# A change to a kernel

A Trainium2 kernel in Tile. Each change is traced through the code before it is run; then its result is given, and at the end why.

## The inputs

The reference program's inputs, by name, type and shape:

~~~text
x: float32 [4, 1024, 1024]
fside_BxSxS_0: float32 [4, 1024, 1024]
cond_512: float32 [4, 256]
L0_cond_w: float32 [1024]
L0_cond_u: float32 [1024]
L0_ffn_workspace: float32 [16, 1024]
L0_ffn_compete_w: float32 [16, 1024]
L0_ffn_compete_b: float32 [16]
L0_ffn_write_w: float32 [1024, 1024]
L0_ffn_write_b: float32 [1024]
L0_ffn_in_proj_w: float32 [3072, 1024]
L0_ffn_in_proj_b: float32 [3072]
L0_ffn_out_proj_w: float32 [1024, 1024]
L0_ffn_out_proj_b: float32 [1024]
L0_ffn_ig_w: float32 [1, 1024]
L0_ffn_ig_b: float32 [1]
L0_ffn_norm_pre_w: float32 [1024]
L0_ffn_norm_post_w: float32 [1024]
~~~

## The kernel

This version passes the check below. Parts that the changes do not touch are left out, as marked.

~~~python
import math
from contextlib import ExitStack
import concourse.bass as bass
import concourse.tile as tile
from concourse import mybir
from concourse.bass import ts
from concourse.masks import make_identity
from concourse._compat import with_exitstack
F32 = mybir.dt.float32
U32 = mybir.dt.uint32
AF = mybir.ActivationFunctionType
ALU = mybir.AluOpType
AX = mybir.AxisListType
PSUM = bass.MemoryType.PSUM
DRAM = bass.MemoryType.DRAM
P = 128
B, L, D = 4, 1024, 1024
S, K, NB = 16, 4, 2
H = 16
HD = D // H
NK = D // P
NT = L // P
NJ = H // 2
R = B * S
C = H * S
EPS = 1e-6
EXP_CLAMP = math.exp(30.0)
DEN_MIN = 1e-8
DEN_MAX = 3e38
GAP_MIN = 1e-9
EXP_LN_SET = 6
SCALE = 1.0 / math.sqrt(HD)
# ... lines 33 to 58 left out
):
    nc = tc.nc
    TD = cond.shape[1]
    dram = ctx.enter_context(tc.tile_pool(name="dram", bufs=1, space=DRAM))
    const = ctx.enter_context(tc.tile_pool(name="const", bufs=1))
    small = ctx.enter_context(tc.tile_pool(name="small", bufs=4))
    rows = [dram.tile([B * L, D], F32, name=f"rows{n}") for n in range(NB)]
    turned_rows = [dram.tile([NT, P, NK, P], F32, name=f"turned_rows{b}") for b in range(B)]
    pin = tc.keep_in_program_order
    def move(dst, src):
        pin(nc.sync.dma_start(dst, src))
    weights = ctx.enter_context(tc.tile_pool(name="weights", bufs=1))
    def wide(name):
        return weights.tile([P, 2, D], F32, tag="wide", bufs=9, name=name)
    def load_rows(w, n, name):
        wj = wide(name)
        move(wj, w[ts(n, 2 * P), :].rearrange("(j p) d -> p j d", p=P))
        return wj
    def load_kv(n, blk):
        j2, w = n // 2, (wk, wv)[n % 2]
        wj = wide(f"wkv{blk}_{n}")
        move(wj, w[ts(j2, 2)].rearrange("j p k c -> p j (k c)"))
        return wj.rearrange("p j (k c) -> p j k c", c=P)
    wo_next, ww_sb, wkv = [], [], []
    def load_ahead(blk, n):
        if blk == 0:
            if n < 4:
                wo_next.append(load_rows(wo, n, f"wp{n}"))
                return
            n -= 4
        if n < 4:
            ww_sb.append(load_rows(ww, n, f"ww{blk}_{n}"))
        else:
            wkv.append(load_kv(n - 4, blk))
    rc_stack = ExitStack()
    rc = rc_stack.enter_context(tc.tile_pool(name="rec_const", bufs=1))
    cond_sb = rc.tile([P, B, TD], F32, name="cond_sb")
    nc.sync.dma_start(cond_sb, cond.partition_broadcast(P))
    w_sb = rc.tile([P, NK], F32, name="w_sb")
    nc.sync.dma_start(w_sb, w_decay)
    ident = const.tile([P, P], F32, name="ident")
    make_identity(nc, ident)
    minus_half = const.tile([P, 1], F32, name="minus_half")
    nc.gpsimd.memset(minus_half, -0.5)
    logits = const.tile([P, L], F32, name="logits")
    nc.gpsimd.memset(logits, 0.0)
    first_row = const.tile([P, 1], F32, name="first_row")
    npost_bc = const.tile([P, D], F32, name="npost_bc")
    cb_col = const.tile([P, 1], F32, name="cb_col")
# ... lines 108 to 111 left out
    npre_sb = const.tile([P, NK], F32, name="npre_sb")
    nc.sync.dma_start(npre_sb, npre)
    cw_sb = const.tile([P, NK, S], F32, name="cw_sb")
# ... lines 115 to 118 left out
    bq_sb = const.tile([P, NJ], F32, name="bq_sb")
    nc.sync.dma_start(bq_sb, bq)
    kv_bias = const.tile([P, NJ, 2], F32, name="kv_bias")
# ... lines 122 to 124 left out
    def load_exp_ln():
        return nc.scalar.add_instruction(
            mybir.InstLoadActFuncSet(
                name=nc.get_next_instruction_name(),
                engine=mybir.EngineType.Activation,
                act_func_set_id=EXP_LN_SET,
            )
        )
    load_exp_ln()
    def inv_rms(total, parts, n, name):
        mean = small.tile([P, n], F32, tag=f"mean{n}", name=f"mean_{name}")
        nc.vector.tensor_scalar(mean[:parts], total, 1.0 / D, EPS, ALU.mult, ALU.add)
        r = small.tile([P, n], F32, tag=f"inv{n}", name=f"inv_{name}")
        nc.gpsimd.tensor_tensor(
            r[:parts], mean[:parts], minus_half[:parts].to_broadcast([parts, n]), ALU.pow
        )
        return r
    lhs = rc.tile([P, NK + 1, 2, S], F32, name="lhs")
# ... lines 143 to 145 left out
    spread = rc.tile([P, B, 2, S], F32, name="spread")
# ... lines 147 to 151 left out
    npost_col = const.tile([P, NK], F32, name="npost_col")
    bo_col = const.tile([P, NK], F32, name="bo_col")
    cw_pad = const.tile([P, NK, 2 * S], F32, name="cw_pad")
    nc.gpsimd.memset(cw_pad, 0.0)
    cw_next = cw_pad[:, :, :S]
    wo_cw = const.tile([P, NJ, S], F32, name="wo_cw")
    u_sb = rc.tile([P, NK], F32, name="u_sb")
    nc.sync.dma_start(u_sb, u)
    decay = rc.tile([P, B, NK], F32, name="decay")
    log_gap = rc.tile([P, B, NK], F32, name="log_gap")
    clamp_gap = rc.tile([P, B, NK], F32, name="clamp_gap")
    turn = rc.tile([P, B, NK], F32, name="turn")
    gain = rc.tile([P, B], F32, name="gain")
    half_log_gain = rc.tile([P, B], F32, name="half_log_gain")
    twice_root = rc.tile([P, B], F32, name="twice_root")
    plus_half = rc.tile([P, 1], F32, name="plus_half")
    minus_ident = rc.tile([P, P], F32, name="minus_ident")
    nc.scalar.activation(w_sb, w_sb, AF.Exp)
    nc.scalar.activation(w_sb, w_sb, AF.Exp, scale=-1.0)
    tf = rc.tile([P, B], F32, name="tf")
    nc.vector.tensor_reduce(tf, cond_sb, AX.X, ALU.add)
    nc.scalar.activation(tf, tf, AF.Exp, scale=-1.0)
    nc.vector.tensor_scalar_add(tf, tf, 1.0)
    nc.vector.reciprocal(tf, tf)
    half = rc.tile([P, B], F32, name="half")
# ... lines 177 to 187 left out
    gap = rc.tile([P, B * NK], F32, name="gap")
# ... lines 189 to 196 left out
    with tc.tile_pool(name="rec", bufs=1) as rec, tc.tile_pool(
        name="rec_ps", bufs=1, space=PSUM
    ) as rec_ps:
        columns = rec_ps.tile([P, 512], F32, name="columns")
# ... lines 201 to 203 left out
        raw = rec_ps.tile([P, L], F32, name="raw")
        def load(i):
            kf = rec.tile([P, L], F32, tag="kf", bufs=4, name=f"kf_{i}")
            move(kf, ft[i // NK, ts(i % NK, P), :])
            return kf
        HK = NK // 2
        gate = {}
        def load_gates(n):
            gate[n] = rec.tile([P, HK, L], F32, tag="gate", bufs=3, name=f"gate{n}")
            for k in range(HK):
                move(gate[n][:, k, :], xt[n // 2, ts(n % 2 * HK + k, P), :])
        def gates(n):
            pin(nc.scalar.activation(gate[n], gate[n], AF.Sigmoid))
            pin(load_exp_ln())
        def gate_of(i):
            return gate[i // HK][:, i % HK, :]
        def terms_exp(i, kf):
            b, k = i // NK, i % NK
            ek = rec.tile([P, L], F32, tag="ek", bufs=2, name=f"ek_{i}")
            pin(nc.scalar.activation(ek, kf, AF.Exp, bias=log_gap[:, b, k : k + 1]))
            return ek
        def terms(i, kf, ek):
            b, k = i // NK, i % NK
            pin(nc.gpsimd.tensor_scalar(ek, ek, clamp_gap[:, b, k : k + 1], 0.0, ALU.min, ALU.max))
            ekv = rec.tile([P, L], F32, tag="ekv", bufs=2, name=f"ekv_{i}")
            pin(nc.gpsimd.tensor_tensor(ekv, ek, kf, ALU.mult))
            return ekv
        def own_exp(i, kf):
            own = rec_ps.tile([P, L], F32, tag="own", bufs=1, name=f"own_{i}")
            pin(nc.scalar.activation(own, kf, AF.Exp, bias=u_sb[:, i % NK : i % NK + 1]))
            return own
        def scan(dst, src, i, start, back):
            dec = dec_ps[:, i // NK, i % NK : i % NK + 1].to_broadcast([P, dst.shape[1]])
            way = slice(None, None, -1) if back else slice(None)
            pin(
                nc.vector.tensor_tensor_scan(
                    dst[:, way], dec, src[:, way], start, ALU.mult, ALU.add
                )
            )
        def sums_a(i, ek, ekv):
            b, k = i // NK, i % NK
            both = rec.tile([P, 2, L], F32, tag="both", bufs=2, name=f"both_{i}")
            scan(both[:, 0, :], ek, i, 0.0, False)
            scan(both[:, 1, :], ekv, i, 0.0, False)
            edge = edge_ps[:, i % 8, :]
            pin(nc.vector.tensor_scalar_mul(edge, both[:, :, L - 1], turn[:, b, k : k + 1]))
            den = both[:, 0, :]
            scan(den, den, i, edge[:, 0:1], True)
            return both, edge
        def den_sum(both, own):
            den = both[:, 0, :]
            pin(nc.vector.scalar_tensor_tensor(den, own, EXP_CLAMP, den, ALU.min, ALU.add))
        def own_value(i, kf, own):
            ov = rec.tile([P, L], F32, tag="ov", bufs=1, name=f"ov_{i}")
            pin(nc.vector.scalar_tensor_tensor(ov, own, EXP_CLAMP, kf, ALU.min, ALU.mult))
            return ov
        def add_negated(num_ps, src, first, halves=(0, 1)):
            for h in halves:
                pin(
                    nc.tensor.matmul(
                        num_ps[:, ts(h, 512)],
                        minus_ident,
                        src[:, ts(h, 512)],
                        start=first,
                        stop=not first,
                    )
                )
        def floor(both):
            den = both[:, 0, :]
            pin(nc.gpsimd.tensor_scalar(den, den, DEN_MAX, DEN_MIN, ALU.min, ALU.max))
        def numerator(i, both, edge):
            num = both[:, 1, :]
            scan(num, num, i, edge[:, 1:2], True)
        def numerator_half(i, both, edge, h):
            num = both[:, 1, ts(h, 512)]
            scan(num, num, i, edge[:, 1:2] if h else both[:, 1, 512:513], True)
        def guess(i, both):
            quo = rec.tile([P, L], F32, tag="quo", bufs=2, name=f"quo_{i}")
            b = i // NK
            pin(nc.scalar.activation(quo, both[:, 0, :], AF.Ln))
            pin(
                nc.scalar.activation(
                    quo, quo, AF.Exp, scale=-1.0, bias=half_log_gain[:, b : b + 1]
                )
            )
            return quo
        def gated(i, both, quo):
            xk = gate_of(i)
            den = both[:, 0, :]
            pin(nc.gpsimd.tensor_tensor(den, den, quo, ALU.mult))
            pin(nc.gpsimd.tensor_tensor(xk, xk, quo, ALU.mult))
        every = slice(0, L)
        def newton(i, both, quo, num_ps, part=every):
            b = i // NK
            pin(
                nc.vector.scalar_tensor_tensor(
                    both[:, 0, part],
                    both[:, 0, part],
                    twice_root[:, b : b + 1],
                    num_ps[:, part],
                    ALU.subtract,
                    ALU.mult,
                )
            )
        def product(i, both, engine, part=every):
            xk = gate_of(i)[:, part]
            pin(engine.tensor_tensor(xk, xk, both[:, 0, part], ALU.mult))
        def square(i, quo, part=every):
            pin(nc.scalar.activation(quo[:, part], gate_of(i)[:, part], AF.Square))
        def contract(i, src, w, halves=(0, 1)):
            b, k = i // NK, i % NK
            rows_b = slice(32 * b, 32 * b + 32)
            for h in halves:
                pin(
                    nc.tensor.matmul(
                        raw[rows_b, ts(h, 512)],
                        lhs[:, w].rearrange("p h s -> p (h s)"),
                        src[:, ts(h, 512)],
                        start=(k == 0 and w == k),
                        stop=(k == NK - 1 and w == NK),
                    )
                )
        def turn_half(i, stage, h):
            xk = gate_of(i)
            ptr = rec_ps.tile([P, 4, P], F32, tag="ptr", bufs=1, name=f"ptr_{i}_{h}")
            for q in range(4):
                pin(nc.tensor.transpose(ptr[:, q, :], xk[:, ts(4 * h + q, P)], ident))
            pin(nc.scalar.copy(stage[:, 4 * h : 4 * h + 4, :], ptr))
        def staged(i):
            return rec.tile([P, NT, P], F32, tag="stage", bufs=1, name=f"stage_{i}")
        def send(i, stage):
            b, k = i // NK, i % NK
            pin(
                nc.scalar.dma_start(
                    rows[0][ts(b, L), ts(k, P)].rearrange("(t p) c -> p t c", p=P), stage
                )
            )
        def store_turned(i):
            b, k = i // NK, i % NK
            move(
                turned_rows[b][:, :, k, :].rearrange("t p c -> p t c"),
                gate_of(i).rearrange("p (t c) -> p t c", c=P),
            )
        def store(i):
            stage = staged(i)
            for h in range(2):
                turn_half(i, stage, h)
            send(i, stage)
        N = B * NK
        kf, ek, ekv, both, edge, own, quo, num_ps = {}, {}, {}, {}, {}, {}, {}, {}
# ... lines 354 to 358 left out
        ek[0] = terms_exp(0, kf[0])
        ek[1] = terms_exp(1, kf[1])
        ekv[0] = terms(0, kf[0], ek[0])
        for i in range(N):
# ... lines 363 to 377 left out
            if older:
                contract(i - 2, quo[i - 2], NK)
                store(i - 2)
            if past:
                gated(i - 1, both[i - 1], quo[i - 1])
            if i + 1 < N:
                ekv[i + 1] = terms(i + 1, kf[i + 1], ek[i + 1])
            den_sum(both[i], own[i])
            floor(both[i])
            if past:
                newton(i - 1, both[i - 1], quo[i - 1], num_ps[i - 1])
                product(i - 1, both[i - 1], nc.gpsimd)
                store_turned(i - 1)
            ov = own_value(i, kf[i], own[i])
            num_ps[i] = rec_ps.tile([P, L], F32, tag="num", bufs=1, name=f"num_{i}")
            add_negated(num_ps[i], ov, True)
            if i < N - 1:
                numerator(i, both[i], edge[i])
            else:
                for h in (1, 0):
                    numerator_half(i, both[i], edge[i], h)
            quo[i] = guess(i, both[i])
            if i + 2 < N:
                ek[i + 2] = terms_exp(i + 2, kf[i + 2])
            if past:
                square(i - 1, quo[i - 1])
                contract(i - 1, gate_of(i - 1), (i - 1) % NK)
            if i < N - 1:
                add_negated(num_ps[i], both[i][:, 1, :], False)
        i = N - 1
        gated(i, both[i], quo[i])
        for h in (1, 0):
            add_negated(num_ps[i], both[i][:, 1, :], False, (h,))
        contract(i - 1, quo[i - 1], NK)
        store(i - 1)
        for h in (1, 0):
            newton(i, both[i], quo[i], num_ps[i], ts(h, 512))
        for h in (1, 0):
            product(i, both[i], nc.vector, ts(h, 512))
            square(i, quo[i], ts(h, 512))
        store_turned(i)
        for h in (1, 0):
            contract(i, gate_of(i), NK - 1, (h,))
            contract(i, quo[i], NK, (h,))
        nc.gpsimd.tensor_tensor(
            cw_next, cw_sb, npost_col.unsqueeze(2).to_broadcast([P, NK, S]), ALU.mult
        )
        raw_sb = rec.tile([P, L], F32, tag="ek", bufs=2, name="raw_sb")
        sq = rec_ps.tile([P, L], F32, tag="own", bufs=1, name="sq")
        mean = rec.tile([P, L], F32, tag="ekv", bufs=2, name="mean_sq")
        root = rec.tile([P, L], F32, tag="ek", bufs=2, name="root")
        eps_col = rc.tile([P, 1], F32, name="eps_col")
        nc.gpsimd.memset(eps_col, EPS)
        spread_cols = spread.rearrange("p b h s -> p (b h s)")
        for h in (1, 0):
            part = ts(h, 512)
            pin(nc.vector.tensor_copy(raw_sb[:, part], raw[:, part]))
            pin(nc.tensor.matmul(sq[:, part], spread_cols, raw_sb[:, part], start=True, stop=True))
            if h == 1:
                stage = staged(i)
                turn_half(i, stage, 0)
        for h in (1, 0):
            part = ts(h, 512)
            pin(
                nc.scalar.activation(root[:, part], sq[:, part], AF.Ln, scale=1.0 / D, bias=eps_col)
            )
            pin(nc.scalar.activation(root[:, part], root[:, part], AF.Exp, scale=-0.5))
            pin(
                nc.vector.tensor_scalar(
                    mean[:, part], sq[:, part], -0.5 / D, -0.5 * EPS, ALU.mult, ALU.add
                )
            )
        turn_half(i, stage, 1)
        send(i, stage)
        for h in (1, 0):
            part = ts(h, 512)
            pin(nc.vector.tensor_tensor(mean[:, part], mean[:, part], root[:, part], ALU.mult))
            pin(nc.vector.tensor_tensor(mean[:, part], mean[:, part], root[:, part], ALU.mult))
            pin(
                nc.vector.scalar_tensor_tensor(
                    root[:, part], mean[:, part], 1.5, root[:, part], ALU.add, ALU.mult
                )
            )
            pin(nc.vector.tensor_tensor(logits[:, part], root[:, part], raw_sb[:, part], ALU.mult))
    rc_stack.close()
    keep = ctx.enter_context(tc.tile_pool(name="keep", bufs=1))
    slots = keep.tile([R, D], F32, name="slots")
    score_bias = keep.tile([P, B, C + S], F32, name="score_bias")
    nc.gpsimd.memset(score_bias[:, :, C:], 0.0)
    bias_rows = keep.tile([P, D], F32, name="bias_rows")
    nc.gpsimd.memset(bias_rows, 0.0)
    stack = keep.tile([P, S], F32, name="stack")
    nc.vector.tensor_reduce(
        stack, ident.rearrange("p (q e) -> p e q", q=4)[:, :S, :], AX.X, ALU.add
    )
    work = ctx.enter_context(tc.tile_pool(name="work", bufs=1))
    wps = ctx.enter_context(tc.tile_pool(name="work_ps", bufs=1, space=PSUM))
    def row(name, parts=P):
        return work.tile([parts, D], F32, tag="row", bufs=5, name=name)
    def trow(name, parts=P):
        return work.tile([parts, D], F32, tag="trow", bufs=3, name=name)
    def fat(name):
        return work.tile([P, D], F32, tag="fat", bufs=2, name=name)
    def half_row(name):
        return work.tile([P, 2 * C + S], F32, tag="half", bufs=2, name=name)[:, : D // 2]
    def bank(tag, name, bufs=2):
        return wps.tile([P, 512], F32, tag=tag, bufs=bufs, name=name)
    def turned(name):
        return wps.tile([P, 4, P], F32, tag="tr", bufs=2, name=name)
    def turn_output_weights(wot, groups):
        for n in groups:
            jb, h = n // 2, n % 2
            pt = turned(f"pwt{jb}_{h}")
            for q in range(4):
                pin(
                    nc.tensor.transpose(
                        pt[:, q, :], wo_next[jb // 2][:, jb % 2, ts(4 * h + q, P)], ident
                    )
                )
            pin(nc.scalar.copy(wot[:, 4 * h : 4 * h + 4, ts(jb, P)], pt))
    def project(wot, sums, n):
        acc = bank("psc", f"acc{n}")
        for o in (0, 2, 4, 6, 1, 3, 5, 7):
            pin(
                nc.tensor.matmul(
                    acc[ts(o // 2, 2 * S), :],
                    cw_pad[:, o, :],
                    wot[:, o, ts(n, 512)],
                    start=(o % 2 == 0),
                    stop=(o % 2 == 1),
                )
            )
        pin(nc.scalar.copy(sums[:, ts(n, 512)], acc))
    def finish_projection(sums):
        pc = bank("aux", "pc", 1)
        for jb in range(NJ):
            pin(
                nc.tensor.matmul(
                    pc[:, ts(jb, S)], sums[:, ts(jb, P)], stack, start=True, stop=True
                )
            )
        pin(nc.scalar.copy(wo_cw.rearrange("p j s -> p (j s)"), pc[:, :P]))
    def write_slots(blk, begin_loads, begin):
        def small_tile(shape, name, dtype=F32):
            return small.tile(shape, dtype, tag=name, bufs=1, name=f"{name}{blk}")
        first, last = blk == 0, blk == NB - 1
        wb_bc = row(f"wb_bc{blk}", R)
        move(wb_bc, wb.partition_broadcast(R))
        if first:
            wot = work.tile([P, B, NK, C + S], F32, tag="km", name="wot")
            wot = wot.rearrange("p b k c -> p (b k c)")[:, : NK * D]
            wot = wot.rearrange("p (o f) -> p o f", f=D)
            sums = fat("sums")
            turn_output_weights(wot, range(8))
        if first:
            pin(nc.vector.tensor_scalar_add(logits, logits, cb_col))
        best = small_tile([P, 8], "best")
        pin(nc.vector.max(best, logits))
        where = small_tile([P, 8], "where", U32)
        pin(nc.vector.max_index(where, best, logits))
        at = small_tile([P, K], "at", U32)
        pin(nc.vector.tensor_scalar_add(at, where[:, :K], first_row))
        neg = small_tile([P, 1], "neg")
        pin(nc.vector.tensor_scalar_mul(neg, best[:, 0:1], -1.0))
        wgt = small_tile([P, K], "wgt")
        den = small_tile([P, 1], "wgt_den")
        pin(nc.scalar.activation(wgt, best[:, :K], AF.Exp, bias=neg, accum_out=den))
        pin(nc.vector.reciprocal(den, den))
        pin(nc.vector.tensor_scalar_mul(wgt, wgt, den))
        got = []
        for k in range(K):
            got.append((trow if k < 3 else row)(f"got{blk}_{k}"))
            nc.gpsimd.indirect_dma_start(
                out=got[k],
                out_offset=None,
                in_=rows[blk][:],
                in_offset=bass.IndirectOffsetOnAxis(ap=at[:, k : k + 1], axis=0),
            )
        if first:
            project(wot, sums, 0)
            turn_output_weights(wot, range(8, 16))
            project(wot, sums, 1)
            pb = bank("aux", "pboc", 1)
            for k in range(NK):
                pin(
                    nc.tensor.matmul(
                        pb[:, :S],
                        bo_col[:, k : k + 1].to_broadcast([P, P]),
                        cw_next[:, k],
                        start=(k == 0),
                        stop=(k == NK - 1),
                    )
                )
            bo_cw = small_tile([P, S], "bo_cw")
            nc.gpsimd.memset(bo_cw, 0.0)
            pin(nc.scalar.copy(bo_cw[:S, :], pb[:S, :S]))
            for n in range(1, 5):
                wkv.append(load_kv(n, blk))
        pin(nc.vector.tensor_add(slots, slots, wb_bc))
        mix = row(f"mix{blk}")
        for k in range(K):
            if k == 0:
                pin(nc.vector.tensor_scalar_mul(mix, got[k], wgt[:, 0:1]))
            else:
                pin(
                    nc.vector.scalar_tensor_tensor(
                        mix, got[k], wgt[:, k : k + 1], mix, ALU.mult, ALU.add
                    )
                )
# ... lines 587 to 617 left out
        for h in range(2):
# ... lines 619 to 624 left out
            pin(
                nc.vector.tensor_tensor(
                    slots_t[:, part],
                    pt.rearrange("p (k r) -> p k r", r=R),
                    npost_col[:, part].unsqueeze(2).to_broadcast([P, 4, R]),
                    ALU.mult,
                )
            )
        junk = row(f"junk{blk}", R)
        total = small_tile([R, 1], "slot_total")
        pin(nc.scalar.activation(junk, slots, AF.Square, accum_out=total))
        if first:
            finish_projection(sums)
        mean = small_tile([R, 1], "slot_mean")
        pin(nc.vector.tensor_scalar(mean, total, 1.0 / D, EPS, ALU.mult, ALU.add))
        inv = small_tile([R, 1], "slot_inv")
        pin(nc.gpsimd.tensor_tensor(inv, mean, minus_half[:R], ALU.pow))
        inv_kv = small_tile([P, 1], "inv_kv")
        pin(nc.vector.tensor_scalar_mul(inv_kv[:R], inv, SCALE))
        pin(nc.vector.tensor_copy(inv_kv[R:], inv))
        pkv = [bank("psc", f"pkv{blk}_{g}") for g in range(2)]
        kv = row(f"kv{blk}")
        diag = [
            fat(f"diag{blk}_{v}").rearrange("p (j b h s) -> p j b h s", b=B, h=2, s=S)
            for v in range(2)
        ]
# ... lines 651 to 664 left out
        def kv_copy(g):
            dst = kv[:, ts(g, 512)]
            if g == 0:
                pin(nc.vector.tensor_scalar_mul(dst, pkv[g], inv_kv))
            else:
                pin(nc.scalar.mul(dst, pkv[g], inv_kv))
# ... lines 671 to 704 left out
        km = work.tile([P, B, NK, C + S], F32, tag="km", name=f"km{blk}")
# ... lines 706 to 709 left out
        for g in range(2):
# ... lines 711 to 743 left out
            pin(
                nc.vector.tensor_copy(
                    score_bias[:, :, ts(g, P)].rearrange("p b (j c) -> p b j c", c=2 * S),
                    pb.rearrange("p (j b c) -> p b j c", b=B, c=2 * S),
                )
            )
        begin(km)
        if not last:
            pin(
                nc.vector.scalar_tensor_tensor(
                    slots, slots, inv, npost_bc[:R, :], ALU.mult, ALU.mult
                )
            )
        vm = [work.tile([P, 2, D], F32, tag=f"vm{b}", name=f"vm{blk}_{b}") for b in range(B)]
        vmc = work.tile([P, B, 2, S], F32, tag="vmc", name=f"vmc{blk}")
        for b in range(B):
            for c in range(2):
                for h in range(2):
                    pm = bank("po", f"pv{blk}_{b}_{c}_{h}")
                    for q in range(4):
                        j = 4 * c + q
                        pin(
                            nc.tensor.matmul(
                                pm[ts(q, 2 * S), :],
                                values[:, j, ts(b, 2 * S)],
# ... lines 769 to 801 left out
    def attention(blk):
        last = blk == NB - 1
        N = B * NT
        junk = logits if last else fat(f"junk{blk}")
        y, xin, xt_g, psc, two, inv, lgs = {}, {}, {}, {}, {}, {}, {}
        lg_ps, maps = {}, {}
        def load(g):
            r = slice(g * P, (g + 1) * P)
            y[g] = row(f"y{blk}_{g}")
            move(y[g], rows[blk][r, :])
            if not last:
                xt_g[g] = trow(f"xt{g}").rearrange("p (k c) -> p k c", c=P)
                move(xt_g[g], turned_rows[g // NT][g % NT])
        def turn_rows(g):
            xt_g[g] = trow(f"xt{blk}_{g}").rearrange("p (k c) -> p k c", c=P)
            for h in range(2):
                ptr = turned(f"ptr{g}_{h}")
                for q in range(4):
                    pin(nc.tensor.transpose(ptr[:, q, :], y[g][:, ts(4 * h + q, P)], ident))
                dst = xt_g[g][:, 4 * h : 4 * h + 4, :]
                pin(nc.vector.tensor_copy(dst, ptr) if h == 0 else nc.scalar.copy(dst, ptr))
        def scores(g):
            n = C if last else C + S
            psc[g] = bank("psc", f"psc{blk}_{g}")
            for k in range(NK):
                pin(
                    nc.tensor.matmul(
                        psc[g][:, :n],
                        xt_g[g][:, k, :],
                        maps["km"][:, g // NT, k, :n],
                        start=(k == 0),
                        stop=(k == NK - 1),
                    )
                )
        def softmax(g):
            n = f"{blk}_{g}"
            two[g] = work.tile([P, 2 * C + S], F32, tag="half", bufs=2, name=f"e{n}")
            e = two[g][:, :C]
            w = C if last else C + S
            pin(nc.vector.tensor_add(two[g][:, :w], psc[g][:, :w], score_bias[:, g // NT, :w]))
            e3 = e.rearrange("p (h s) -> p h s", s=S)
            mx = small.tile([P, H], F32, tag="mx", name=f"mx{n}")
            pin(nc.vector.tensor_reduce(mx, e3, AX.X, ALU.max))
            pin(
                nc.vector.tensor_tensor(
                    e3, e3, mx.unsqueeze(2).to_broadcast([P, H, S]), ALU.subtract
                )
            )
            pin(nc.scalar.activation(e, e, AF.Exp))
        def softmax_sum(g):
            n = f"{blk}_{g}"
            e = two[g][:, :C]
            e3 = e.rearrange("p (h s) -> p h s", s=S)
            den = small.tile([P, H], F32, tag="den", name=f"den{n}")
            pin(nc.vector.tensor_reduce(den, e3, AX.X, ALU.add))
            pin(nc.vector.reciprocal(den, den))
            pin(
                nc.gpsimd.tensor_tensor(
                    e3, e3, den.unsqueeze(2).to_broadcast([P, H, S]), ALU.mult
                )
            )
        def turn_weights(g):
            if last:
                pet = bank(("aux", "lg")[g % 2], f"pet{blk}_{g}", 1)[:, :C]
            else:
                pet = turned(f"pet{blk}_{g}").rearrange("p q c -> p (q c)")[:, :C]
            pet = pet.rearrange("p (q c) -> p q c", c=P)
            for h in range(2):
                pin(nc.tensor.transpose(pet[:, h, :], two[g][:, ts(h, P)], ident))
            pin(nc.scalar.copy(two[g][:, C + S :].rearrange("p (h t) -> p h t", h=2), pet))
        def output(g):
            b = g // NT
            vm = maps["vm"][b]
            et = two[g][:, C + S :]
            for h in range(2):
                po = bank("po", f"po{blk}_{g}_{h}")
                for c in range(2):
                    pin(
                        nc.tensor.matmul(
                            po,
                            et[:, ts(c, P)],
                            vm[:, c, ts(h, 512)],
                            start=(c == 0),
                            stop=(c == 1),
                        )
                    )
                half = y[g][:, ts(h, 512)]
                pin(nc.vector.tensor_add(half, po, half))
            if last:
                return
            pc = bank("aux", f"poc{g}", 1)[:, :S]
            for c in range(2):
                pin(
                    nc.tensor.matmul(
                        pc,
                        et[:, ts(c, P)],
                        maps["vmc"][:, b, c, :],
                        start=(c == 0),
                        stop=(c == 1),
                    )
                )
            lgs[g] = small.tile([P, S], F32, tag="lgs", name=f"lgs{g}")
            pin(nc.vector.tensor_add(lgs[g], pc, two[g][:, C : C + S]))
        def square_sum(src, name):
            total = small.tile([P, 1], F32, tag="total", name=f"total_{name}")
            pin(nc.scalar.activation(junk, src, AF.Square, accum_out=total))
            return total
        def inverse_root(total, name):
            mean = small.tile([P, 1], F32, tag="mean", name=f"mean_{name}")
            pin(nc.vector.tensor_scalar(mean, total, 1.0 / D, EPS, ALU.mult, ALU.add))
            r = small.tile([P, 1], F32, tag="inv", bufs=6, name=f"inv{name}")
            pin(nc.gpsimd.tensor_tensor(r, mean, minus_half, ALU.pow))
            return r
        def norm(g, total):
            inv[g] = inverse_root(total, f"{blk}_{g}")
            pin(nc.vector.scalar_tensor_tensor(y[g], y[g], inv[g], npost_bc, ALU.mult, ALU.mult))
            if not last:
                move(rows[blk + 1][g * P : (g + 1) * P, :], y[g])
        def next_logits(g, r):
            pin(
                nc.vector.scalar_tensor_tensor(
                    lgs[g], lgs[g], inv[g], r.to_broadcast([P, S]), ALU.mult, ALU.mult
                )
            )
        def turn_logits(g):
            b, t = g // NT, g % NT
            part = slice(32 * b, 32 * b + S)
            if t % 4 == 0:
                lg_ps[b, t // 4] = bank("lg", f"lg{g}", 1)
            lg = lg_ps[b, t // 4]
            pin(nc.tensor.transpose(lg[:S, ts(t % 4, P)], lgs[g], ident))
            if t % 4 == 3:
                pin(
                    nc.scalar.activation(
                        logits[part, ts(t // 4, 512)], lg[:S, :], AF.Identity, bias=cb_col[:S]
                    )
                )
        def begin_loads():
            for g in range(3):
                load(g)
        def begin(km):
            maps["km"] = km
            if last:
                turn_rows(0)
            scores(0)
            softmax(0)
            softmax_sum(0)
            if last:
                turn_rows(1)
        def run(vm, vmc):
            maps["vm"], maps["vmc"] = vm, vmc
            turn_weights(0)
            for g in range(N + 1):
                here, next_, past = g < N, g + 1 < N, g > 0
                if g + 3 < N:
                    load(g + 3)
                if here and last:
                    xin[g] = fat(f"xin{g}")
                    move(xin[g], x[g // NT, ts(g % NT, P), :])
                if not last and 4 <= g < 4 + 2 * 9 and g % 2 == 0:
                    load_ahead(blk + 1, (g - 4) // 2)
                if past and not last:
                    total_n = square_sum(y[g - 1], f"n{g - 1}")
                if next_:
                    scores(g + 1)
                    softmax(g + 1)
                if past and not last:
                    inv_n = inverse_root(total_n, f"n{g - 1}")
                if next_:
                    softmax_sum(g + 1)
                if past and last:
                    pin(nc.gpsimd.tensor_add(y[g - 1], y[g - 1], xin[g - 1]))
                    move(out[(g - 1) // NT, ts((g - 1) % NT, P), :], y[g - 1])
                if next_ and past and not last:
                    next_logits(g - 1, inv_n)
                if here:
                    output(g)
                if past and not last:
                    if not next_:
                        next_logits(g - 1, inv_n)
                    turn_logits(g - 1)
                if last and g + 2 < N:
                    turn_rows(g + 2)
                if next_:
                    turn_weights(g + 1)
                if here:
                    total = square_sum(y[g], f"{blk}_{g}")
                    norm(g, total)
        return begin_loads, begin, run
    for b in range(B):
        move(slots[ts(b, S), :], space)
    for blk in range(NB):
        begin_loads, begin, run = attention(blk)
        run(*write_slots(blk, begin_loads, begin))
def kernel(**inputs):
# ... lines 997 to 1030 left out
    for name, v in laid.items():
        v = _np.ascontiguousarray(v)
        arrays[f"in_{name}_dram"] = v
        args.append(
            nc.dram_tensor(
# ... lines 1036 to 1038 left out
    args.append(nc.dram_tensor("out_0_dram", (B, L, D), _mybir.dt.float32, kind="ExternalOutput").ap())
# ... lines 1040 to 1044 left out
~~~

## The check

Each version is built for the chip and then run in the instruction-level simulator with its race detector on. The run must end, and the outputs must be finite and agree with the reference within bounds. A version can fail by a data race, a semaphore race, a deadlock, NaN or inf, wrong values, a read of memory that it has not written, or a refusal by the build. The simulator fills memory that was never written with NaN and refuses most reads of bytes that still belong to an earlier tile. Tile gives a tile its slot at its first write; tiles of one tag take their slots in the order in which the code first writes them, while other ready work may be reordered; a deadlock over slots is found when the kernel is built. The race detector takes semaphore waits and drains, with what follows from them, as order. Queue order serves between TensorE's matmuls and transposes, except in the row-tile case below; on another engine it does not order a compute instruction's write after an earlier compute instruction's read, whatever the distance. It also counts as data races, when nothing orders them, two engines on one PSUM bank and 32-partition quadrant, reads included; two matmuls from different row tiles of one tiling mode into one bank and quadrant; and two Pool instructions in which different Q7 cores both read or both write the same 16 partitions, the cores being counted from each operand's start partition. A wait on an engine's compute instruction covers its earlier compute instructions. Most reads of SBUF or PSUM bytes last written under another tensor's name are refused, padding included.

## Change 1, to the kernel above

~~~diff
--- before.py
+++ after.py
@@ -277,27 +277,32 @@
         def numerator_half(i, both, edge, h):
             num = both[:, 1, ts(h, 512)]
             scan(num, num, i, edge[:, 1:2] if h else both[:, 1, 512:513], True)
-        def guess(i, both):
+        every = slice(0, L)
+        def guess(i, both, parts=(every,)):
             quo = rec.tile([P, L], F32, tag="quo", bufs=2, name=f"quo_{i}")
             b = i // NK
-            pin(nc.scalar.activation(quo, both[:, 0, :], AF.Ln))
-            pin(
-                nc.scalar.activation(
-                    quo, quo, AF.Exp, scale=-1.0, bias=half_log_gain[:, b : b + 1]
-                )
-            )
+            for part in parts:
+                pin(nc.scalar.activation(quo[:, part], both[:, 0, part], AF.Ln))
+                pin(
+                    nc.scalar.activation(
+                        quo[:, part],
+                        quo[:, part],
+                        AF.Exp,
+                        scale=-1.0,
+                        bias=half_log_gain[:, b : b + 1],
+                    )
+                )
             return quo
-        def gated(i, both, quo):
-            xk = gate_of(i)
-            den = both[:, 0, :]
-            pin(nc.gpsimd.tensor_tensor(den, den, quo, ALU.mult))
-            pin(nc.gpsimd.tensor_tensor(xk, xk, quo, ALU.mult))
-        every = slice(0, L)
-        def newton(i, both, quo, num_ps, part=every):
+        def gated(i, both, quo, part=every):
+            xk = gate_of(i)[:, part]
+            den = both[:, 0, part]
+            pin(nc.gpsimd.tensor_tensor(den, den, quo[:, part], ALU.mult))
+            pin(nc.gpsimd.tensor_tensor(xk, xk, quo[:, part], ALU.mult))
+        def newton(i, both, quo, num_ps, part=every, out=None):
             b = i // NK
             pin(
                 nc.vector.scalar_tensor_tensor(
-                    both[:, 0, part],
+                    both[:, 0, part] if out is None else out[:, part],
                     both[:, 0, part],
                     twice_root[:, b : b + 1],
                     num_ps[:, part],
@@ -305,9 +310,9 @@
                     ALU.mult,
                 )
             )
-        def product(i, both, engine, part=every):
+        def product(i, factor, engine, part=every):
             xk = gate_of(i)[:, part]
-            pin(engine.tensor_tensor(xk, xk, both[:, 0, part], ALU.mult))
+            pin(engine.tensor_tensor(xk, xk, factor[:, part], ALU.mult))
         def square(i, quo, part=every):
             pin(nc.scalar.activation(quo[:, part], gate_of(i)[:, part], AF.Square))
         def contract(i, src, w, halves=(0, 1)):
@@ -386,79 +391,87 @@
             floor(both[i])
             if past:
                 newton(i - 1, both[i - 1], quo[i - 1], num_ps[i - 1])
-                product(i - 1, both[i - 1], nc.gpsimd)
+                product(i - 1, both[i - 1][:, 0, :], nc.gpsimd)
                 store_turned(i - 1)
             ov = own_value(i, kf[i], own[i])
             num_ps[i] = rec_ps.tile([P, L], F32, tag="num", bufs=1, name=f"num_{i}")
             add_negated(num_ps[i], ov, True)
-            if i < N - 1:
-                numerator(i, both[i], edge[i])
-            else:
-                for h in (1, 0):
-                    numerator_half(i, both[i], edge[i], h)
+            if i == N - 1:
+                break
+            numerator(i, both[i], edge[i])
             quo[i] = guess(i, both[i])
             if i + 2 < N:
                 ek[i + 2] = terms_exp(i + 2, kf[i + 2])
             if past:
                 square(i - 1, quo[i - 1])
                 contract(i - 1, gate_of(i - 1), (i - 1) % NK)
-            if i < N - 1:
-                add_negated(num_ps[i], both[i][:, 1, :], False)
+            add_negated(num_ps[i], both[i][:, 1, :], False)
         i = N - 1
-        gated(i, both[i], quo[i])
-        for h in (1, 0):
-            add_negated(num_ps[i], both[i][:, 1, :], False, (h,))
-        contract(i - 1, quo[i - 1], NK)
-        store(i - 1)
-        for h in (1, 0):
-            newton(i, both[i], quo[i], num_ps[i], ts(h, 512))
-        for h in (1, 0):
-            product(i, both[i], nc.vector, ts(h, 512))
-            square(i, quo[i], ts(h, 512))
-        store_turned(i)
-        for h in (1, 0):
-            contract(i, gate_of(i), NK - 1, (h,))
-            contract(i, quo[i], NK, (h,))
+        halves = [(h, ts(h, 512)) for h in (1, 0)]
+        raw_sb = rec.tile([P, L], F32, tag="ov", bufs=1, name="raw_sb")
+        sq = rec_ps.tile([P, L], F32, tag="own", bufs=1, name="sq")
+        eps_col = rc.tile([P, 1], F32, name="eps_col")
+        nc.gpsimd.memset(eps_col, EPS)
+        spread_cols = spread.rearrange("p b h s -> p (b h s)")
         nc.gpsimd.tensor_tensor(
             cw_next, cw_sb, npost_col.unsqueeze(2).to_broadcast([P, NK, S]), ALU.mult
         )
-        raw_sb = rec.tile([P, L], F32, tag="ek", bufs=2, name="raw_sb")
-        sq = rec_ps.tile([P, L], F32, tag="own", bufs=1, name="sq")
-        mean = rec.tile([P, L], F32, tag="ekv", bufs=2, name="mean_sq")
-        root = rec.tile([P, L], F32, tag="ek", bufs=2, name="root")
-        eps_col = rc.tile([P, 1], F32, name="eps_col")
-        nc.gpsimd.memset(eps_col, EPS)
-        spread_cols = spread.rearrange("p b h s -> p (b h s)")
-        for h in (1, 0):
-            part = ts(h, 512)
+        quo[i] = guess(i, both[i], [part for _, part in halves])
+        square(i - 1, quo[i - 1])
+        for h, part in halves:
+            numerator_half(i, both[i], edge[i], h)
+            gated(i, both[i], quo[i], part)
+            add_negated(num_ps[i], both[i][:, 1, :], False, (h,))
+        for h, part in halves:
+            newton(i, both[i], quo[i], num_ps[i], part, num_ps[i])
+            product(i, num_ps[i], nc.vector, part)
+            square(i, quo[i], part)
+        def spread_squares(h, part):
             pin(nc.vector.tensor_copy(raw_sb[:, part], raw[:, part]))
             pin(nc.tensor.matmul(sq[:, part], spread_cols, raw_sb[:, part], start=True, stop=True))
-            if h == 1:
-                stage = staged(i)
-                turn_half(i, stage, 0)
-        for h in (1, 0):
-            part = ts(h, 512)
+        for h, part in halves:
+            contract(i - 1, gate_of(i - 1), NK - 2, (h,))
+            if h == 0:
+                spread_squares(*halves[0])
+            contract(i - 1, quo[i - 1], NK, (h,))
+            contract(i, gate_of(i), NK - 1, (h,))
+            contract(i, quo[i], NK, (h,))
+        store_turned(i)
+        root = rec.tile([P, L], F32, tag="quo", bufs=2, name="root")
+        square_root = rec.tile([P, L], F32, tag="ekv", bufs=2, name="square_root")
+        def norm_root(part):
             pin(
                 nc.scalar.activation(root[:, part], sq[:, part], AF.Ln, scale=1.0 / D, bias=eps_col)
             )
             pin(nc.scalar.activation(root[:, part], root[:, part], AF.Exp, scale=-0.5))
-            pin(
-                nc.vector.tensor_scalar(
-                    mean[:, part], sq[:, part], -0.5 / D, -0.5 * EPS, ALU.mult, ALU.add
-                )
-            )
-        turn_half(i, stage, 1)
-        send(i, stage)
-        for h in (1, 0):
-            part = ts(h, 512)
-            pin(nc.vector.tensor_tensor(mean[:, part], mean[:, part], root[:, part], ALU.mult))
-            pin(nc.vector.tensor_tensor(mean[:, part], mean[:, part], root[:, part], ALU.mult))
+            pin(nc.scalar.activation(square_root[:, part], root[:, part], AF.Square))
+        def norm_logits(part):
+            t = square_root[:, part]
+            pin(nc.vector.scalar_tensor_tensor(t, sq[:, part], EPS * D, t, ALU.add, ALU.mult))
             pin(
                 nc.vector.scalar_tensor_tensor(
-                    root[:, part], mean[:, part], 1.5, root[:, part], ALU.add, ALU.mult
-                )
-            )
-            pin(nc.vector.tensor_tensor(logits[:, part], root[:, part], raw_sb[:, part], ALU.mult))
+                    t, t, -3.0 * D, root[:, part], ALU.add, ALU.mult
+                )
+            )
+            pin(
+                nc.vector.scalar_tensor_tensor(
+                    t, t, -0.5 / D, raw[:, part], ALU.mult, ALU.mult
+                )
+            )
+            pin(nc.vector.tensor_scalar_add(logits[:, part], t, cb_col))
+        norm_root(halves[0][1])
+        spread_squares(*halves[1])
+        norm_logits(halves[0][1])
+        norm_root(halves[1][1])
+        norm_logits(halves[1][1])
+        turn = rec_ps.tile([P, NT, P], F32, tag="num", bufs=1, name="turn")
+        for t in range(NT):
+            pin(nc.tensor.transpose(turn[:, t, :], gate_of(i - 1)[:, ts(t, P)], ident))
+        stage = staged(i - 1)
+        for h in range(2):
+            pin(nc.scalar.copy(stage[:, 4 * h : 4 * h + 4, :], turn[:, 4 * h : 4 * h + 4, :]))
+        send(i - 1, stage)
+        store(i)
     rc_stack.close()
     keep = ctx.enter_context(tc.tile_pool(name="keep", bufs=1))
     slots = keep.tile([R, D], F32, name="slots")
@@ -472,6 +485,9 @@
     )
     work = ctx.enter_context(tc.tile_pool(name="work", bufs=1))
     wps = ctx.enter_context(tc.tile_pool(name="work_ps", bufs=1, space=PSUM))
+    wot = work.tile([P, B, NK, C + S], F32, tag="km", name="wot")
+    wot = wot.rearrange("p b k c -> p (b k c)")[:, : NK * D]
+    wot = wot.rearrange("p (o f) -> p o f", f=D)
     def row(name, parts=P):
         return work.tile([parts, D], F32, tag="row", bufs=5, name=name)
     def trow(name, parts=P):
@@ -524,13 +540,8 @@
         wb_bc = row(f"wb_bc{blk}", R)
         move(wb_bc, wb.partition_broadcast(R))
         if first:
-            wot = work.tile([P, B, NK, C + S], F32, tag="km", name="wot")
-            wot = wot.rearrange("p b k c -> p (b k c)")[:, : NK * D]
-            wot = wot.rearrange("p (o f) -> p o f", f=D)
             sums = fat("sums")
             turn_output_weights(wot, range(8))
-        if first:
-            pin(nc.vector.tensor_scalar_add(logits, logits, cb_col))
         best = small_tile([P, 8], "best")
         pin(nc.vector.max(best, logits))
         where = small_tile([P, 8], "where", U32)
@@ -557,20 +568,6 @@
             project(wot, sums, 0)
             turn_output_weights(wot, range(8, 16))
             project(wot, sums, 1)
-            pb = bank("aux", "pboc", 1)
-            for k in range(NK):
-                pin(
-                    nc.tensor.matmul(
-                        pb[:, :S],
-                        bo_col[:, k : k + 1].to_broadcast([P, P]),
-                        cw_next[:, k],
-                        start=(k == 0),
-                        stop=(k == NK - 1),
-                    )
-                )
-            bo_cw = small_tile([P, S], "bo_cw")
-            nc.gpsimd.memset(bo_cw, 0.0)
-            pin(nc.scalar.copy(bo_cw[:S, :], pb[:S, :S]))
             for n in range(1, 5):
                 wkv.append(load_kv(n, blk))
         pin(nc.vector.tensor_add(slots, slots, wb_bc))
@@ -633,8 +630,6 @@
         junk = row(f"junk{blk}", R)
         total = small_tile([R, 1], "slot_total")
         pin(nc.scalar.activation(junk, slots, AF.Square, accum_out=total))
-        if first:
-            finish_projection(sums)
         mean = small_tile([R, 1], "slot_mean")
         pin(nc.vector.tensor_scalar(mean, total, 1.0 / D, EPS, ALU.mult, ALU.add))
         inv = small_tile([R, 1], "slot_inv")
@@ -758,6 +753,22 @@
         vmc = work.tile([P, B, 2, S], F32, tag="vmc", name=f"vmc{blk}")
         for b in range(B):
             for c in range(2):
+                if first and b == 0 and c == 1:
+                    finish_projection(sums)
+                    pb = bank("aux", "pboc", 1)
+                    for k in range(NK):
+                        pin(
+                            nc.tensor.matmul(
+                                pb[:, :S],
+                                bo_col[:, k : k + 1].to_broadcast([P, P]),
+                                cw_next[:, k],
+                                start=(k == 0),
+                                stop=(k == NK - 1),
+                            )
+                        )
+                    bo_cw = small_tile([P, S], "bo_cw")
+                    nc.gpsimd.memset(bo_cw, 0.0)
+                    pin(nc.scalar.copy(bo_cw[:S, :], pb[:S, :S]))
                 for h in range(2):
                     pm = bank("po", f"pv{blk}_{b}_{c}_{h}")
                     for q in range(4):
@@ -813,13 +824,15 @@
                 xt_g[g] = trow(f"xt{g}").rearrange("p (k c) -> p k c", c=P)
                 move(xt_g[g], turned_rows[g // NT][g % NT])
         def turn_rows(g):
+            ptr = [turned(f"ptr{g}_{h}") for h in range(2)]
+            for h in range(2):
+                for q in range(4):
+                    pin(nc.tensor.transpose(ptr[h][:, q, :], y[g][:, ts(4 * h + q, P)], ident))
             xt_g[g] = trow(f"xt{blk}_{g}").rearrange("p (k c) -> p k c", c=P)
-            for h in range(2):
-                ptr = turned(f"ptr{g}_{h}")
-                for q in range(4):
-                    pin(nc.tensor.transpose(ptr[:, q, :], y[g][:, ts(4 * h + q, P)], ident))
-                dst = xt_g[g][:, 4 * h : 4 * h + 4, :]
-                pin(nc.vector.tensor_copy(dst, ptr) if h == 0 else nc.scalar.copy(dst, ptr))
+            return [
+                lambda h=h: pin(nc.scalar.copy(xt_g[g][:, 4 * h : 4 * h + 4, :], ptr[h]))
+                for h in range(2)
+            ]
         def scores(g):
             n = C if last else C + S
             psc[g] = bank("psc", f"psc{blk}_{g}")
@@ -912,11 +925,34 @@
             r = small.tile([P, 1], F32, tag="inv", bufs=6, name=f"inv{name}")
             pin(nc.gpsimd.tensor_tensor(r, mean, minus_half, ALU.pow))
             return r
-        def norm(g, total):
-            inv[g] = inverse_root(total, f"{blk}_{g}")
+        def norm(g):
+            inv[g] = inverse_root(square_sum(y[g], f"{blk}_{g}"), f"{blk}_{g}")
             pin(nc.vector.scalar_tensor_tensor(y[g], y[g], inv[g], npost_bc, ALU.mult, ALU.mult))
             if not last:
                 move(rows[blk + 1][g * P : (g + 1) * P, :], y[g])
+        def norm_last(g):
+            total = square_sum(y[g], f"{blk}_{g}")
+            z = row(f"z{blk}")
+            for h in range(2):
+                part = ts(h, 512)
+                pin(nc.vector.tensor_tensor(z[:, part], y[g][:, part], npost_bc[:, part], ALU.mult))
+            inv[g] = inverse_root(total, f"{blk}_{g}")
+            if last:
+                for h in range(2):
+                    part = ts(h, 512)
+                    pin(
+                        nc.vector.scalar_tensor_tensor(
+                            y[g][:, part], z[:, part], inv[g], xin[g][:, part], ALU.mult, ALU.add
+                        )
+                    )
+                    move(out[g // NT, ts(g % NT, P), part], y[g][:, part])
+                return
+            total = square_sum(z, f"n{g}")
+            pin(nc.scalar.mul(y[g], z, inv[g]))
+            move(rows[blk + 1][g * P : (g + 1) * P, :], y[g])
+            for _ in range(2):
+                pin(nc.vector.tensor_tensor(total, total, inv[g], ALU.mult))
+            next_logits(g, inverse_root(total, f"n{g}"))
         def next_logits(g, r):
             pin(
                 nc.vector.scalar_tensor_tensor(
@@ -942,12 +978,16 @@
         def begin(km):
             maps["km"] = km
             if last:
-                turn_rows(0)
+                for copy in turn_rows(0):
+                    copy()
             scores(0)
+            if last:
+                copies = turn_rows(1)
+                copies[0]()
             softmax(0)
+            if last:
+                copies[1]()
             softmax_sum(0)
-            if last:
-                turn_rows(1)
         def run(vm, vmc):
             maps["vm"], maps["vmc"] = vm, vmc
             turn_weights(0)
@@ -960,16 +1000,22 @@
                     move(xin[g], x[g // NT, ts(g % NT, P), :])
                 if not last and 4 <= g < 4 + 2 * 9 and g % 2 == 0:
                     load_ahead(blk + 1, (g - 4) // 2)
-                if past and not last:
+                if past and here and not last:
                     total_n = square_sum(y[g - 1], f"n{g - 1}")
                 if next_:
                     scores(g + 1)
+                    turn = last and g + 2 < N
+                    if turn:
+                        copies = turn_rows(g + 2)
+                        copies[0]()
                     softmax(g + 1)
-                if past and not last:
+                    if turn:
+                        copies[1]()
+                if past and here and not last:
                     inv_n = inverse_root(total_n, f"n{g - 1}")
                 if next_:
                     softmax_sum(g + 1)
-                if past and last:
+                if past and here and last:
                     pin(nc.gpsimd.tensor_add(y[g - 1], y[g - 1], xin[g - 1]))
                     move(out[(g - 1) // NT, ts((g - 1) % NT, P), :], y[g - 1])
                 if next_ and past and not last:
@@ -977,16 +1023,13 @@
                 if here:
                     output(g)
                 if past and not last:
-                    if not next_:
+                    if here and not next_:
                         next_logits(g - 1, inv_n)
                     turn_logits(g - 1)
-                if last and g + 2 < N:
-                    turn_rows(g + 2)
                 if next_:
                     turn_weights(g + 1)
                 if here:
-                    total = square_sum(y[g], f"{blk}_{g}")
-                    norm(g, total)
+                    (norm if next_ else norm_last)(g)
         return begin_loads, begin, run
     for b in range(B):
         move(slots[ts(b, S), :], space)
~~~

### Trace

1. The hunks, in order.
   - `guess`, `gated`, `newton`, `product`: gain part arguments; `newton` gains an `out`, `product` takes a factor AP.
   - Recurrence tail: the loop breaks at i = 31. `raw_sb` moves to tag "ov", `root` to "quo", `square_root` takes "ekv", and `turn` is a new PSUM tile of tag "num". The logits formula is rewritten with `cb_col` folded in, and the stores of 30 and 31 go last.
   - `wot`: its `tile()` call (tag "km") moves out of `write_slots`.
   - `write_slots`: the `cb_col` add is removed. `finish_projection(sums)` and the `pboc`/`bo_cw` block move into the `vm` loop at b = 0, c = 1.
   - `turn_rows`: holds both "tr" banks and returns its copies.
   - `norm`/`norm_last`: the last group gets its own path, with a `z` tile of tag "row".
   - `begin`/`run`: reordered for the new `turn_rows`; the trip g = N does less.

2. Which work of 30 and 31 remains after the break? Trip 31 has done `contract(29, quo, NK)`, `store(29)`, `gated(30)`, `newton(30)`, `product(30)`, `store_turned(30)` and the first half of `num_ps[31]`. The tail then issues `guess(31)`, `square(30)`, the two numerator halves, `gated(31)`, the second `add_negated`, and `newton`, `product` and `square` for 31. All four contracts follow per half. `contract(i - 1, gate_of(i - 1), NK - 2, (h,))` uses w = 6, and 30 % 8 = 6. The last contract per half has k = 7, w = 8 and so carries `stop`. Nothing is lost.

3. Are the operands of the new `newton` legal? It reads `both` in SBUF and `num_ps` in PSUM, with an SBUF pointer scalar, and writes fp32 to PSUM. The Trainium skill's PSUM page allows one PSUM tensor input and 4-byte writes on VectorE. `product` on `nc.vector` then reads one PSUM input. The halves lie in different 2 KiB banks, and Tile orders the same-bank accesses of PE and VectorE. Legal.

4. Tail slots.
   - "quo" has two: `quo[31]` replaces `quo[29]`, which trip 31's contract has read. `root` replaces `quo[30]`, whose last contract precedes `norm_root`.
   - "ov" has one: `raw_sb` follows the matmuls of `ov_31`.
   - "own": `sq` follows `own_31`.
   - "num": `turn` follows `product(31)`.
   - "stage" has one: `stage_30` is sent before `stage_31` is written, and `send` does not depend on `stage_31`.

   The Python name `turn` is rebound, but `sums_a` was last called inside the loop. The tile name "turn" is used twice; what the builder makes of that is not shown.

5. Is the new logits formula the same? First t = (sq + EPS·D)·r² = D·m·r². Then (t − 3D)·r, then times −0.5/D and raw, gives 0.5·(3 − m·r²)·r·raw. The old form was (1.5 − 0.5·m·r²)·r·raw. They agree, and `cb_col` is added once, the later add being deleted. Each instruction has one PSUM tensor input.

6. Does `spread_squares(*halves[0])` read a finished bank? It is called at h = 0, after the h = 1 trip has issued its stopping matmul. It reads columns 512 to 1023 while PE accumulates in the other bank. Closed.

7. The moved `finish_projection(sums)`. `sums = fat("sums")` takes tag "fat", whose definition is `tag="fat", bufs=2`. Its first write is in `project(wot, sums, 0)`: `pin(nc.scalar.copy(sums[:, ts(n, 512)], acc))`. Its last read is in `finish_projection`: `pc[:, ts(jb, S)], sums[:, ts(jb, P)], stack`. Which fat tiles are written between? `diag` is `[fat(f"diag{blk}_{v}")... for v in range(2)]`, two of them. In the old text the read of `sums` stood before `diag`, so the peak was two. Now, for blk = 0, the count is:
   - slot 0: `sums`, live until b = 0, c = 1 of the `vm` loop;
   - slot 1: `diag0_0`;
   - `diag0_1`: no free slot until `sums` or `diag0_0` is released.

   `junk0` is another fat tile but is first written in `run`, later.

8. Is `diag0_1` needed before `finish_projection`? The pinned matmul of the `vm` loop reads `values[:, j, ts(b, 2 * S)]`, an index of 8 values of j by 128 columns. That is the shape of a `diag` tile with b, h, s joined (8 × 4·2·16 = 1024), so `values` fits the second diag tile. The assignment itself is in left-out lines. At b = 0, c = 0 these matmuls come before the c = 1 test `if first and b == 0 and c == 1`. The PE order is pinned, so `finish_projection` cannot overtake them.

9. The chain then reads: matmul pv0_0_0 waits for the write of `diag0_1`; that write waits for a slot; the slot of `sums` frees only after `finish_projection`; `finish_projection` waits on PE behind pv0_0_0. This is a cycle if slot 0 is the only source.

10. Could `diag0_0` free its slot first? It would have to finish all its reads, presumably the key-map matmuls that fill `km`, without any instruction pinned behind the first write of `diag0_1`. `kv` holds scaled keys in partitions 0 to 63 and values in 64 to 127 (`inv_kv[:R]`, `inv_kv[R:]`), so one turned block serves both, and both diag tiles would naturally be filled from it before `km`. Some of the copies that fill `km` would then be pinned behind the fill of `diag0_1`, which closes this exit too. The filling lines are left out, so this exit is unlikely rather than excluded.

11. Other consequences of the move. `wo_cw` and `bo_cw` are now written at b = 0, c = 1; the users of `vmc` are in left-out lines, and a use after the c loop would be in order. "aux" has one bank, and `pc` is copied out before `pboc` is first written. `wot` is first written where it was before, so its earlier `tile()` call changes no slot, and its last read precedes `km0`.

12. `turn_rows` in the last block: both `ptr` tiles fill the two "tr" banks, and `pet` uses "aux" or "lg" there, so nothing else competes. At trip g, copies of g + 2 write a `trow` slot; three slots hold g, g + 1, g + 2, and `scores(g)` is done. `y[g + 2]` was loaded at trip g − 1. Trip N − 1 has `g + 2 < N` false and skips it. Closed.

13. `norm_last`: `z` is written after y has reached N − 1 = 31, so it takes an old row slot of the five. For block 0, `total` of z² is multiplied twice by `inv`, giving the sum of squares of the normalised row; `next_logits(31, ...)` then precedes `turn_logits(31)` at trip 32. `next_logits(30)` runs at trip 31 under `here and not next_`. In the last block `xin[31]` is added in the fused form, and the output of 30 is still moved at trip 31. Every output row is written once.

14. Weighing: the tail, the formula and the last group close. The fault is the longer life of `sums` in a two-slot tag that two diag tiles need before the PE can reach the read that frees it. It arises from pinned order, so it does not depend on timing, and by the check's description such a slot cycle is found at build. The remaining doubt is the left-out filling of `diag`. The forecast is a deadlock over the "fat" slots.

Verdict before the run: it deadlocks (chance of passing: 10 in 100).

### Result

The version deadlocked.

~~~text
DeadlockException: Deadlock detected!
Tile diag0_1_2169 (needed by I-2171, InstMemset from kernel.py::647) is waiting for a slot of tag 'fat' of pool 'work' (bufs=2); all of that tag's slots are held by diag0_0_2168, sums_1942.
Tile pk0_4_0_2309 (needed by I-2310, InstMatmult from kernel.py::713) is waiting for a slot of tag 'psc' of pool 'work_ps' (bufs=2); all of that tag's slots are held by pk0_0_0_2276, pk0_2_0_2288.
Tile xt3_2577 (needed by I-2578, InstDMACopy from kernel.py::69) is waiting for a slot of tag 'trow' of pool 'work' (bufs=3); all of that tag's slots are held by xt0_2255, xt1_2259, xt2_2263.
If the tiles on a line above must be live at the same time, raise bufs= for their tag or give some of them another tag.
  line 1083, in kernel: with _tile.TileContext(nc) as tc:
~~~

## Trying a fix

Steps 7 to 9 found this: line one says diag0_1, memset at line 647, waits on two 'fat' slots held by diag0_0 and sums. The pk0_4_0 and xt3 lines likely follow. The repair must hold sums elsewhere; tag "vm3" stays unused until b = 3.

~~~diff
--- before.py
+++ after.py
@@ -541,5 +541,5 @@
         move(wb_bc, wb.partition_broadcast(R))
         if first:
-            sums = fat("sums")
+            sums = work.tile([P, 2, D], F32, tag="vm3", name="sums")[:, 0, :]
             turn_output_weights(wot, range(8))
         best = small_tile([P, 8], "best")
~~~

Both fat slots are then free for the diag pair, and finish_projection keeps its new place. Tag "vm3" already has this shape, so no space is added; vm0_3 should be first written at b = 3, after the read of sums at b = 0 on the pinned PE. The main risk is a fault that the deadlock hid: an early use of wo_cw or bo_cw in left-out lines, or trouble in the rewritten tail or norm_last. Chance of passing: 80 in 100.

The patched version passed the check.

The run confirms that the deadlock is gone and that nothing hidden behind it fails the check; the patched version was not run on a chip. The patch cures the fault and takes back no part of the change. It likely adds no wait either, since writes of `vm0_3` likely follow PE work pinned behind the read of `sums`; the lines that write it are left out. The try's "stays unused until b = 3" rested on left-out lines. Its "The repair must hold sums elsewhere" is too strong: a third "fat" buffer might also do, for 4 KiB per partition, if there is room, and so might the old place of the read.

## Why change 1 failed

The check's rule decides the case: a tile takes its slot at its first write, and a tag gives no more slots than its `bufs`. A slot that a first write wants must therefore be freed by accesses that do not wait for that write.

Before the change, `finish_projection(sums)` stood right after the `slot_total` activation, ahead of the first write of either `diag` tile. The two slots of "fat" were enough there. The change put that read on the pinned PE behind the first matmuls of the `vm` loop.

On a chip. The build stops while the instructions are being ordered, so no program exists and nothing reaches a chip.

The trace in hindsight. Steps 7 to 9 decided it, and the first tile line of the message bears them out.

Step 5 is false in "Each instruction has one PSUM tensor input": of the four in `norm_logits`, two read PSUM (`sq`, then `raw`) and two read none; at most one holds.

Step 1 is false in that `newton` and `product` gain part arguments: both already had `part=every`, and only `guess` and `gated` gain one. Step 11 is false in that the users of `vmc` are left out: `output` prints a read of it, and what is left out is where `wo_cw` and `bo_cw` are read. Step 12 is false for g = 0 in that `y[g + 2]` was loaded at trip g − 1: `begin_loads` loads `y[2]`. None of these slips bears on the verdict.

Steps 8 and 10 rested on left-out lines and a guess about what fills and reads `diag`. The result settles step 10's doubt: `diag0_0` still held its slot. The patched version keeps the second tile named "turn" and passes, which settles step 4's doubt about that name.

To carry over. When a change moves a tile's last read later, list the tiles of its tag first written in between and compare the live count with `bufs`, then check whether that read waits, directly or through other work, for work needing one of them.
